# A change to a kernel

A Trainium2 kernel in raw Bass. Each change is traced through the code before it is run; then its result is given, and at the end why.

## The inputs

From the reference program:

~~~python
kernel_name = 'mk_flamingo_gated_d1_seqx_r4_4de3cc'
~~~

The reference program's inputs, by name, type and shape:

~~~text
x: float32 [16, 256, 512]
ctx_2048: float32 [16, 256, 512]
g_xattn: float32 [1]
g_ffn: float32 [1]
L0_xattn_Wh: float32 [4, 128, 128]
L0_xattn_wg_w: float32 [512, 512]
L0_xattn_wo_w: float32 [512, 512]
L0_xattn_gn_gamma: float32 [512]
L0_xattn_gn_beta: float32 [512]
L0_ffn_gate_w: float32 [8, 512]
L0_ffn_expert_gate: float32 [8, 352, 512]
L0_ffn_expert_up: float32 [8, 352, 512]
L0_ffn_expert_down: float32 [8, 512, 352]
L0_ffn_shared_gate: float32 [704, 512]
L0_ffn_shared_up: float32 [704, 512]
L0_ffn_shared_down: float32 [512, 704]
~~~

## The kernel

This version passes the check below. Parts that the changes do not touch are left out, as marked.

~~~python
import numpy as np
import concourse.bass as bass
from concourse import mybir
from contextlib import ExitStack
F32, F32R, BF16, I32 = mybir.dt.float32, mybir.dt.float32r, mybir.dt.bfloat16, mybir.dt.int32
ALU = mybir.AluOpType
ACT = mybir.ActivationFunctionType
AX = mybir.AxisListType
P = 128
B, S, DIM = 16, 256, 512
H, HD = 4, 128
NT = B * S // P
KC = DIM // P
# ... lines 14 to 48 left out
    return (P, 2 * INT) if c < KC else (min(P, INT - (c - KC) * P), DIM)
def chunk_in_dram(io, x, c):
    return io["gu_chunk"](x, c) if c < KC else io["down_chunk"](x, c - KC, chunk_shape(c)[0])
def scores_stage(nc, io, keep):
    ctx = ExitStack()
    with ctx:
        def sb(name, shape, dt):
            return ctx.enter_context(nc.sbuf_tensor(name, shape, dt))
        def pb(name, shape):
            return ctx.enter_context(nc.psum_tensor(name, shape, F32))
        def sem(name):
            return ctx.enter_context(nc.semaphore(name))
        ident, at_hi, at_lo, gates = keep["ident"], keep["at_hi"], keep["at_lo"], keep["gates"]
        x_in = sb("x_in", [P, 2, 2, DIM], F32)
        xn = sb("xn", [P, 2, 2, DIM], F32)
        xt_hi = sb("xt_hi", [P, 2, 2, KC, P], F32R)
        xt_lo = sb("xt_lo", [P, 2, 2, KC, P], F32R)
        ct_in = sb("ct_in", [P, 2, H, S], F32)
        ct_hi = sb("ct_hi", [P, 2, H, S], F32R)
# ... lines 68 to 74 stand in the diff
        g_lo = sb("g_lo", [P, H, HD], F32R)
        wht = sb("wht", [P, H, HD], F32)
        zeros = sb("zeros", [P, DIM], BF16)
        stats = sb("stats", [P, 2, 2, 6], F32)
        mv = sb("mv", [P, 2, 2, 2], F32)
        sd = sb("sd", [P, 2, 2], F32)
        rstd = sb("rstd", [P, 2, 2], F32)
        eps = sb("eps", [P, 1], F32)
        decay = sb("decay", [P, 3, DIM], F32)
        wg_in = sb("wg_in", [P, KC, DIM], F32)
        masked = wg_in
        stage = sb("stage", [P, 2, 2 * INT], F32)
        parts = sb("parts", [P, 2, 2, 2 * INT], BF16)
        s_ps = pb("s_ps", [P, 3, DIM])
        t_ps = pb("t_ps", [P, 2, DIM])
        q_ps = pb("q_ps", [P, 2, DIM])
        w_ps = pb("w_ps", [P, DIM])
# ... lines 92 to 98 stand in the diff
        xt_made, xt_high, xt_low = sem("xt_made"), sem("xt_high"), sem("xt_low")
        q_made, q_high, q_low = sem("q_made"), sem("q_high"), sem("q_low")
# ... lines 101 to 107 stand in the diff
        block = ctx.enter_context(nc.Block())
        def bank(t, i):
            return t[:, i, :]
        def a_part(t, i):
            return t[:, 2 * i:2 * i + 2, 0, :] if i < 2 else t[:, :, 1, P:S]
        def masked_part(i):
# ... lines 114 to 123 stand in the diff
                    sp.dma_start(x_in[:, k, :, :], io["x_batch"](b)).then_inc(x_loaded[k], 16)
# ... lines 125 to 143 stand in the diff
                act.activation(sd[:, k, :], mv[:, k, :, 1], ACT.Sqrt, bias=eps[:, 0:1]).then_inc(sd_ready, 1)
            def xt_high_part(b, k):
                for q in range(2):
                    act.wait_ge(xt_made, 2 * b + q + 1)
                    wait(act, gate_made, 2 * b - 2)
                    act.activation(xt_hi[:, k, q, :, :], bank(t_ps, q).rearrange("p (k t) -> p k t", k=KC),
                                   ACT.Copy).then_inc(xt_high, 1)
            def ct_high_part(b, k):
                act.wait_ge(ct_loaded[k], 16 * (b // 2) + 16 if isinstance(b, int) else (b - k) * 8 + 16)
                wait(act, s_added, b - 1)
                act.activation(ct_hi[:, k, :, :], ct_in[:, k, :, :], ACT.Copy).then_inc(ct_high, 1)
            def gate_out(b, q):
                act.wait_ge(gate_made, 2 * b + q + 1)
                wait(act, gate_store[q], 16 * b)
                act.activation(w_out[:, q, :], w_ps[:, :], ACT.Relu).then_inc(gate_relu, 1)
                act.wait_ge(gate_relu, 2 * b + q + 1)
                act.dma_start(io["gate_tile"](b, q), w_out[:, q, :]).then_inc(gate_store[q], 16)
# ... lines 161 to 171 stand in the diff
                    for n in ("wh", "c_in"):
                        high = keep[{"wh": "wh_hi", "c_in": "c_hi"}[n]]
                        flat = [t[:, :, :] if n == "wh" else t[:, :, :, :] for t in (high, keep[n])]
                        act.activation(flat[0], flat[1], ACT.Copy).then_inc(mix_high, 1)
                for i in range(2):
                    act.wait_ge(q_made, 2 * b + i + 1)
                    wait(act, s_added, b)
                    act.activation(q_hi[:, 2 * i:2 * i + 2, :], bank(q_ps, i).rearrange("p (h s) -> p h s", h=2),
                                   ACT.Copy).then_inc(q_high, 1)
                if is_between(b, 0, B - 1):
                    xt_high_part(b + 1, 1 - k)
                    ct_high_part(b + 1, 1 - k)
                if is_between(b, 0, B - 2):
                    root(b + 2, k)
                if isinstance(b, int) and b == B - 1:
                    gate_out(B - 2, 1)
                else:
                    gate_out(b, 0)
# ... lines 190 to 195 stand in the diff
            gate_out(B - 1, 0)
            for i in range(3):
                act.wait_ge(a_ready, i + 1)
                act.activation(a_part(at_hi, i), masked_part(i), ACT.Copy).then_inc(a_high, 1)
            gate_out(B - 1, 1)
        @block.vector
        def _(dve):
            links = [0]
            def link(ins):
                links[0] += 1
                ins.then_inc(chain, 1)
                dve.wait_ge(chain, links[0])
            dve.memset(eps[:, :], LN_EPS).then_inc(eps_set, 1)
            dve.memset(zeros[:, :], 0.0).then_inc(zero_set, 1)
            def moments(b, k, n):
                dve.wait_ge(x_loaded[k], (b - k) * 8 + 16)
                for q in range(2):
                    ins = dve.bn_stats(stats[:, k, q, :], x_in[:, k, q, :])
# ... lines 214 to 220 left out
                dve.reciprocal(rstd[:, k, :], sd[:, k, :]).then_inc(chain, 1)
                dve.wait_ge(chain, n + 2)
                wait(dve, xt_made, 2 * b - 2)
                for q in range(2):
                    ins = dve.tensor_scalar(xn[:, k, q, :], x_in[:, k, q, :], mv[:, k, q, 0:1],
                                            rstd[:, k, q:q + 1], ALU.subtract, ALU.mult)
                ins.then_inc(xn_ready, 1)
            def xt_low_part(b, k):
                for q in range(2):
                    dve.wait_ge(xt_high, 2 * b + q + 1)
                    dve.tensor_tensor(xt_lo[:, k, q, :, :], bank(t_ps, q).rearrange("p (k t) -> p k t", k=KC),
                                      xt_hi[:, k, q, :, :].bitcast(F32), ALU.subtract).then_inc(xt_low, 1)
            def ct_low_part(b, k):
                dve.wait_ge(ct_high, b + 1)
                dve.tensor_tensor(ct_lo[:, k, :, :], ct_in[:, k, :, :], ct_hi[:, k, :, :].bitcast(F32),
                                  ALU.subtract).then_inc(ct_low, 1)
            moments(0, 0, 0)
            normalise(0, 0, 0)
# ... lines 239 to 251 stand in the diff
                for i in range(2):
                    dve.wait_ge(q_high, 2 * b + i + 1)
                    dve.tensor_tensor(q_lo[:, 2 * i:2 * i + 2, :], bank(q_ps, i).rearrange("p (h s) -> p h s", h=2),
                                      q_hi[:, 2 * i:2 * i + 2, :].bitcast(F32), ALU.subtract).then_inc(q_low, 1)
                if is_between(b, 0, B - 1):
                    xt_low_part(b + 1, 1 - k)
                    ct_low_part(b + 1, 1 - k)
                if is_between(b, 0, B - 2):
                    normalise(b + 2, k, 2 * b + 4)
                if isinstance(b, int) and b == B - 2:
                    dve.wait_ge(mix_high, 2)
                    dve.tensor_tensor(keep["wh_lo"][:, :, :], keep["wh"][:, :, :], keep["wh_hi"][:, :, :].bitcast(F32),
                                      ALU.subtract)
                    for n in range(2):
                        dve.tensor_tensor(keep["c_lo"][:, n, :, :], keep["c_in"][:, n, :, :],
                                          keep["c_hi"][:, n, :, :].bitcast(F32), ALU.subtract)
            pairs(dve, B, 2, step)
            links[0] = 2 * B
            dve.wait_ge(decay_loaded, 16)
            for i in range(3):
                m = masked[:, i, :]
                dve.wait_ge(s_abs, i + 1)
                link(dve.tensor_tensor(m, m, decay[:, i, :], ALU.mult))
                dve.tensor_scalar(m, m, 1.0, None, ALU.max).then_inc(a_ready, 1)
            for i in range(3):
                dve.wait_ge(a_high, i + 1)
                dve.tensor_tensor(a_part(at_lo, i), masked_part(i), a_part(at_hi, i).bitcast(F32),
                                  ALU.subtract).then_inc(a_split, 1)
        @block.gpsimd
        def _(pool):
            links = [0]
            def link(ins):
                links[0] += 1
                ins.then_inc(pool_chain, 1)
                pool.wait_ge(pool_chain, links[0])
            pool.memset(at_hi[:, :, 1, 0:P].bitcast(F32), 1.0).then_inc(upper_set, 1)
            pool.memset(at_lo[:, :, 1, 0:P].bitcast(F32), 0.0).then_inc(upper_set, 1)
# ... lines 289 to 295 stand in the diff
            pe.wait_ge(zero_set, 1)
            for i in range(3):
                pe.matmul(bank(s_ps, i), zeros[:, 0:P], zeros[:, :], start=True, stop=False, skip_group_check=True)
            def turn(b, k):
                pe.wait_ge(xn_ready, b + 1)
                for q in range(2):
                    wait(pe, xt_low, 2 * b + q - 1)
                    for c in range(KC):
                        mm = pe.transpose(t_ps[:, q, c * P:(c + 1) * P], xn[:, k, q, c * P:(c + 1) * P], ident[:, :])
                    mm.then_inc(xt_made, 1)
            def gate(b, k, q):
                wait(pe, gate_relu, 2 * b + q)
                for c in range(KC):
                    for n, (a, w) in enumerate(((xt_hi, wg_hi), (xt_hi, wg_lo), (xt_lo, wg_hi))):
# ... lines 310 to 315 stand in the diff
                pe.wait_ge(xt_high, 2 * b + 2)
                pe.wait_ge(xt_low, 2 * b + 2)
                for i in range(2):
                    wait(pe, q_low, 2 * b + i - 1)
                    for h in (2 * i, 2 * i + 1):
                        out = q_ps[:, i, (h % 2) * S:(h % 2 + 1) * S]
                        for n, (g, a) in enumerate(((g_hi, xt_hi), (g_hi, xt_lo), (g_lo, xt_hi))):
                            mm = pe.matmul(out, g[:, h, :], a[:, k, :, h, :], start=(n == 0), stop=(n == 2))
                    mm.then_inc(q_made, 1)
                if is_between(b, 0, B - 1):
                    turn(b + 1, 1 - k)
                if isinstance(b, int) and b == 0:
                    pe.wait_ge(wg_split, 1)
                if isinstance(b, int) and b == B - 1:
                    gate(B - 2, 1 - k, 1)
                else:
                    gate(b, k, 0)
                pe.wait_ge(q_high, 2 * b + 2)
# ... lines 334 to 348 left out
def shared_weights(pool, io, keep, stage, parts, stage_loaded, parts_store, link):
    wu, wd = (keep["shu_hi"], keep["shu_lo"]), (keep["shd_hi"], keep["shd_lo"])
# ... lines 351 to 380 left out
def mix_stage(nc, io, keep):
    ctx = ExitStack()
    with ctx:
        def sb(name, shape, dt):
            return ctx.enter_context(nc.sbuf_tensor(name, shape, dt))
        def pb(name, shape):
            return ctx.enter_context(nc.psum_tensor(name, shape, F32))
        def sem(name):
            return ctx.enter_context(nc.semaphore(name))
        ident, at_hi, at_lo, gates, logits = (keep[n] for n in ("ident", "at_hi", "at_lo", "gates", "logits"))
# ... lines 391 to 399 left out
        xn = sb("xn2", [P, 2, DIM], F32)
        xt = sb("xt_f", [P, 2, DIM], F32)
        xt16 = sb("xt16", [P, 2, 2, DIM], BF16)
        c_in, c_hi, c_lo, wh_hi, wh_lo = (keep[n] for n in ("c_in", "c_hi", "c_lo", "wh_hi", "wh_lo"))
# ... lines 404 to 415 left out
        x_rstd = sb("x_rstd", [P, 2, 2], F32)
        eps = sb("eps2", [P, 2], F32)
        u_ps = pb("u_ps", [P, 2, DIM])
        o_ps = pb("o_ps", [P, 2, DIM])
        t_ps = pb("t2_ps", [P, 2, DIM])
        y_ps = pb("y_ps", [P, 2, DIM])
        def two(name):
            return [sem(name + "0"), sem(name + "1")]
        wo_in = sem("wo_in")
        consts_in, weights_high, weights_split, eps_set = (
            sem("consts2_in"), sem("weights_high"), sem("weights_split"), sem("eps2_set"))
        c_loaded, x_loaded, w_loaded = two("c_loaded"), two("x2_loaded"), two("w_loaded")
        c_high, c_low, u_made, u_high, u_low = (sem("c_high"), sem("c_low"), sem("u_made"), sem("u_high"), sem("u_low"))
        o_made, o_var, o_root, o_scale, n_ready, z_ready = (
            sem("o_made"), sem("o_var"), sem("o_root"), sem("o_scale"), sem("n_ready"), sem("z_ready"))
        zt_made, zt_high, zt_low, y_made, x1_ready = (
            sem("zt_made"), sem("zt_high"), sem("zt_low"), sem("y_made"), sem("x1_ready"))
        x_var, x_root, x_scale, xn_ready = sem("x_var"), sem("x_root"), sem("x_scale"), sem("xn2_ready")
# ... lines 434 to 440 stand in the diff
                step(b, b % 2)
            with e.Fori(0, (B - 6) // 2) as i:
                step(2 * i + 4, 0)
                step(2 * i + 5, 1)
            for b in range(B - 2, B + 2):
                step(b, b % 2)
        @block.sync
        def _(sp):
            sp.dma_start(wo[:, :, :], io["wo"]).then_inc(wo_in, 16)
            sp.dma_start(wr[:, :, :], io["wr"]).then_inc(consts_in, 16)
# ... lines 451 to 456 stand in the diff
                sp.dma_start(io["x1_tile"](b, q), x1[:, q, :]).then_inc(x1_store[q], 16)
                sp.dma_start(io["xn_tile"](b, q), xn[:, q, :]).then_inc(xn_store[q], 16)
            def step(b, k):
                if is_between(b, 0, B - 1):
                    wait(sp, z_ready, 2 * b)
                    sp.dma_start(w_in[:, 1 - k, :, :], io["gate_batch"](b + 1)).then_inc(w_loaded[1 - k], 16)
                if is_between(b, 0, B):
                    wait(sp, x1_ready, 2 * b - 2)
                    sp.dma_start(x_in[:, k, :, :], io["x_batch"](b)).then_inc(x_loaded[k], 16)
# ... lines 466 to 471 stand in the diff
                        sp.wait_ge(xt_low, 2 * (b - 2) + q + 1)
                        sp.dma_start(io["xt_tile"](b - 2, q), xt16[:, q, :, :]).then_inc(xt_store[q], 16)
# ... lines 474 to 483 stand in the diff
            def c_high_part(b, k):
                act.wait_ge(c_loaded[k], (b - k) * 8)
                wait(act, u_made, 2 * b - 2)
                act.activation(c_hi[:, k, :, :], c_in[:, k, :, :], ACT.Copy).then_inc(c_high, 1)
            def u_high_part(b):
                for i in range(2):
                    act.wait_ge(u_made, 2 * b + i + 1)
                    wait(act, o_made, 2 * b)
                    act.activation(u_hi[:, 2 * i:2 * i + 2, :], u_ps[:, i, :].rearrange("p (h s) -> p h s", h=2),
                                   ACT.Copy).then_inc(u_high, 1)
            def norm_o(b, q):
                act.wait_ge(o_var, 2 * b + q + 1)
                act.activation(o_sd[:, q:q + 1], o_mv[:, q, 1:2], ACT.Sqrt, bias=eps[:, 1:2]).then_inc(o_root, 1)
                act.wait_ge(o_scale, 2 * b + q + 1)
                wait(act, z_ready, 2 * b + q - 1)
                act.activation(nrm[:, q, :], o_ps[:, q, :], ACT.Identity, bias=o_rstd[:, q, 1:2],
                               scale=o_rstd[:, q, 0:1]).then_inc(n_ready, 1)
            def norm_x(b, q):
# ... lines 502 to 505 left out
                wait(act, xn_store[q], 16 * b)
# ... lines 507 to 511 left out
            def step(b, k):
# ... lines 513 to 530 left out
                if is_between(b - 2, 0, B):
                    for q in range(2):
                        act.wait_ge(xt_copied, 2 * (b - 2) + q + 1)
                        wait(act, xt_store[q], 16 * (b - 2))
# ... lines 535 to 541 left out
        def _(dve):
# ... lines 543 to 557 left out
            def residual(b, q, n):
                dve.wait_ge(y_made, 2 * b + q + 1)
                dve.wait_ge(x_loaded[kof(b, q)], xcount(b))
                wait(dve, x1_store[q], 16 * b)
                wait(dve, xn_ready, 2 * b + q - 1)
                dve.scalar_tensor_tensor(out=x1[:, q, :], in0=y_ps[:, q, :], scalar=gates[:, 2:3],
# ... lines 564 to 625 left out
        def _(pool):
            def c_low_part(b, k):
                pool.wait_ge(c_high, b - 1)
                pool.tensor_tensor(c_lo[:, k, :, :], c_in[:, k, :, :], c_hi[:, k, :, :].bitcast(F32),
                                   ALU.subtract).then_inc(c_low, 1)
            pool.wait_ge(consts_in, 96)
            def step(b, k):
                if is_between(b, 0, B):
                    for q in range(2):
                        i = 2 * b + q
                        pool.wait_ge(n_ready, i + 1)
                        pool.tensor_tensor(nrm[:, q, :], nrm[:, q, :], affine[:, 0, :], ALU.mult).then_inc(pool_chain, 1)
                        pool.wait_ge(pool_chain, 2 * i + 1)
                        pool.tensor_tensor(nrm[:, q, :], nrm[:, q, :], affine[:, 1, :], ALU.add).then_inc(pool_chain, 1)
                        pool.wait_ge(pool_chain, 2 * i + 2)
                        pool.wait_ge(w_loaded[k], (b - k) * 8 + 16)
                        wait(pool, zt_made, i - 3)
                        pool.tensor_tensor(z[:, k, q, :], nrm[:, q, :], w_in[:, k, q, :], ALU.mult).then_inc(z_ready, 1)
                if is_between(b, 0, B - 2):
                    c_low_part(b + 2, k)
# ... lines 646 to 652 stand in the diff
                for i in range(2):
                    wait(pe, u_low, 2 * b + i - 1)
                    for h in (2 * i, 2 * i + 1):
                        n = 0
                        for kt in range(2):
                            for c, a in ((c_hi, at_hi), (c_hi, at_lo), (c_lo, at_hi)):
                                mm = pe.matmul(u_ps[:, i, (h % 2) * S:(h % 2 + 1) * S], c[:, k, kt, h * HD:(h + 1) * HD],
                                               a[:, h, kt, :], start=(n == 0), stop=(n == 5))
                                n += 1
                    mm.then_inc(u_made, 1)
            attend(0, 0)
            def step(b, k):
                if is_between(b, 0, B):
                    pe.wait_ge(u_high, 2 * b + 2)
                    pe.wait_ge(u_low, 2 * b + 2)
                    for q in range(2):
                        wait(pe, n_ready, 2 * b + q - 1)
                        for h in range(H):
# ... lines 671 to 680 left out
                        mm.then_inc(zt_made, 1)
                if is_between(b, 0, B - 1):
                    attend(b + 1, 1 - k)
                if is_between(b - 2, 0, B):
                    for q in range(2):
                        pe.wait_ge(xn_ready, 2 * (b - 2) + q + 1)
                        wait(pe, r_kept, 2 * (b - 3) + q + 1)
                        for c in range(KC):
                            mm = pe.transpose(t_ps[:, q, c * P:(c + 1) * P], xn[:, q, c * P:(c + 1) * P], ident[:, :])
                        mm.then_inc(xt_made, 1)
                if isinstance(b, int) and b == 1:
                    pe.wait_ge(weights_split, 1)
                if is_between(b - 1, 0, B):
                    for q in range(2):
                        pe.wait_ge(zt_low, 2 * (b - 1) + q + 1)
                        pe.wait_ge(zt_high, 2 * (b - 1) + q + 1)
                        for c in range(KC):
                            for n, (a, w) in enumerate(((zt_hi, wo_hi), (zt_hi, wo_lo), (zt_lo, wo_hi))):
# ... lines 699 to 704 stand in the diff
                        for c in range(KC):
                            mm = pe.matmul(t_ps[:, q, 0:E], xt[:, q, c * P:(c + 1) * P], wr[:, c, :], start=(c == 0),
                                           stop=(c == KC - 1))
                        mm.then_inc(r_made, 1)
            batches(pe, step)
def ffn_stage(nc, io, keep):
    ctx = ExitStack()
    with ctx:
        def sb(name, shape, dt):
            return ctx.enter_context(nc.sbuf_tensor(name, shape, dt))
        def pb(name, shape):
            return ctx.enter_context(nc.psum_tensor(name, shape, F32))
        def sem(name):
            return ctx.enter_context(nc.semaphore(name))
        def two(name):
            return [sem(name + "0"), sem(name + "1")]
        ident, gates, logits = keep["ident"], keep["gates"], keep["logits"]
        shu = (keep["shu_hi"], keep["shu_lo"])
        shd = (keep["shd_hi"], keep["shd_lo"])
        ex = sb("ex", [P, E, EXW], BF16)
        xt, tri, ones, iota, token = (keep[n] for n in ("xt_parts", "tri", "ones", "iota", "token"))
# ... lines 726 to 748 left out
        before = pool_row[:, 1, 0:NT * E].rearrange("p (t e) -> p t e", e=E)
# ... lines 750 to 760 left out
        pool_zero, first_loaded = sem("pool_zero"), sem("first_loaded")
# ... lines 762 to 764 left out
        put_done = two("put_done")
        chunk_loaded = [sem(f"chunk_loaded{i}") for i in range(3)]
        chunk_high, chunk_low = sem("chunk_high"), sem("chunk_low")
        xt_loaded, acc_loaded, acc_store = keep["xt_loaded"], two("acc_loaded"), two("acc_store")
# ... lines 769 to 771 left out
        xg_loaded, xe_made, xe_high, xe_low, y_store = two("xg_loaded"), sem("xe_made"), sem("xe_high"), sem("xe_low"), two("y_store")
        y_loaded, row_loaded, out_store = ([sem(f"{n}{k}") for k in range(3)] for n in ("y_loaded", "row_loaded", "out_store"))
        row_ready = sem("row_ready")
        block = ctx.enter_context(nc.Block())
# ... lines 776 to 796 left out
        def inside(t, late, d):
            return not isinstance(t, int) or (TA if late else 0) <= t + d < (NT if late else TA)
# ... lines 799 to 806 left out
        def _(sp):
            def load_xt(t, k, late):
                if late and isinstance(t, int) and t < TA + 2:
                    sp.wait_ge(gu_made, UA + NJ - 1 + t - TA)
                else:
                    wait(sp, gu_made, unit_of(t, late) - 2)
                sp.dma_start(xt[:, k, :, :], io["xt_row"](t)).then_inc(xt_loaded[k], 16)
            def load_acc(t, k):
                wait(sp, acc_store[k], (t - k) * 8)
                sp.dma_start(acc[:, k, :], io["x1_row"](t)).then_inc(acc_loaded[k], 16)
            def store_acc(t, k):
                sp.wait_ge(acc_ready, t + 1)
                sp.dma_start(io["acc_row"](t), acc[:, k, :]).then_inc(acc_store[k], 16)
            def load_row(m, k):
                wait(sp, row_ready, m - 2)
                sp.dma_start(row_in[:, k, :], io["acc_row"](m)).then_inc(row_loaded[k], 16)
            def store_out(m, k):
                sp.wait_ge(row_ready, m + 1)
                sp.dma_start(io["out_row"](m), out_row[:, k, :]).then_inc(out_store[k], 16)
            def load_chunk(y, c):
# ... lines 827 to 841 stand in the diff
                        load_chunk(y + k, c)
            for t in range(2):
                early(t, t % 2, 0)
            with sp.Fori(0, (TA - 4) // 2) as i:
                early(2 * i + 2, 0, i + 1)
                early(2 * i + 3, 1, i + 1)
            for t in range(TA - 2, TA):
                early(t, t % 2, t // 2)
            store_acc(TA - 1, 1)
            def routed(j, k):
                if isinstance(j, int) and j == NJ - 2:
                    load_xt(TA, 0, True)
                    load_acc(TA, 0)
                if isinstance(j, int) and j == NJ - 1:
                    load_xt(TA + 1, 1, True)
                sp.wait_ge(y_ready, j + 1)
                sp.dma_start(io["y_rows"](j), y_out[:, k, :]).then_inc(y_store[k], 16)
            pairs(sp, NJ, 2, routed)
            def late(i):
                t = 2 * i + TA
                if inside(t, True, 1) and not (isinstance(i, int) and i == 0):
                    load_xt(t + 1, 1, True)
                if inside(t, True, -1):
# ... lines 865 to 868 left out
                if inside(t, True, -1):
                    store_acc(t - 1, 1)
                load_acc(t + 1, 1)
                if inside(t, True, 2):
                    load_xt(t + 2, 0, True)
                if inside(t, True, -1):
                    store_out(3 * i - 1, 2)
                load_row(3 * i + 2, 2)
                if inside(t, True, 2):
                    store_acc(t, 0)
                    load_acc(t + 2, 0)
# ... lines 880 to 885 left out
        def _(act):
# ... lines 887 to 912 left out
            def shared(t, k, late, y=None):
# ... lines 914 to 924 left out
                if inside(t, late, 1):
# ... lines 926 to 962 left out
        def _(dve):
# ... lines 964 to 990 left out
            def weights():
# ... lines 992 to 997 left out
                link(dve.tensor_scalar(den, den, gates[:, 3:4], None, ALU.mult))
# ... lines 999 to 1041 left out
            def acc_of(t, k, late):
                dve.wait_ge(down_made, unit_of(t, late) + 2)
                dve.wait_ge(acc_loaded[k], (t - k) * 8 + 16)
                dve.scalar_tensor_tensor(out=acc[:, k, :], in0=y_ps[:, k, :], scalar=gates[:, 3:4], in1=acc[:, k, :],
# ... lines 1046 to 1054 left out
            def shared(t, k, late, y=None):
# ... lines 1056 to 1068 left out
                if inside(t, late, -1):
                    acc_of(t - 1, 1 - k, late)
                if inside(t, late, 1):
# ... lines 1072 to 1112 left out
                    combine(3 * i - 1, 2, i - 1)
                shared(2 * i + TA + 1, 1, True)
                combine(3 * i, 0, i)
                combine(3 * i + 1, 1, i)
            pairs(dve, NJ, 2, routed)
            h_of(unit_of(TA, True), 0)
            late_pairs(dve, late)
            done = 3 * (NT - TA) // 2 - 1
            combine(done, 2, done // 3)
            combine(NT - 2, (NT - 2) % 3, (NT - 2) // 3, acc[:, 0, :])
            acc_of(NT - 1, 1, True)
            combine(NT - 1, (NT - 1) % 3, (NT - 1) // 3, acc[:, 1, :])
        @block.gpsimd
        def _(pool):
            links = [0]
            def link(ins):
                links[0] += 1
                ins.then_inc(pool_zero, 1)
                pool.wait_ge(pool_zero, links[0])
            link(pool.memset(slot_token[:, :], 0))
            pool.dma_start(io["table"], slot_token[:, :]).then_inc(table_clear, 16)
            link(pool.memset(ex[PAD:P, :, EXW - 2 * DIM:EXW], 0.0))
            pool.wait_ge(table_clear, 16)
            pool.wait_ge(slots_ready, 1)
            def put(i, k):
                wait(pool, put_done[k], 64 * ((i - k) // 2) if isinstance(i, int) else (i - k) * 32)
                two_tiles = slice(2 * i, 2 * i + 2) if isinstance(i, int) else bass.ds(2 * i, 2)
                pool.tensor_copy(put_at[:, k, :, :], table_at[:, :, two_tiles]).then_inc(staged, 1)
                pool.tensor_copy(put_token[:, k, :], token[:, two_tiles]).then_inc(staged, 1)
                wait_alone(pool, staged, 2 * i + 2, passed)
                for r in range(2):
                    for q in range(2):
                        pool.indirect_dma_start(io["table_cells"], bass.IndirectOffsetOnAxis(ap=put_at[:, k, r, q:q + 1], axis=0),
                                                put_token[:, k, q:q + 1], None).then_inc(put_done[k], 16)
            pairs(pool, NT // 2, 2, put)
            def fetch(j, k):
                wait(pool, xe_made, j - 1)
                pool.tensor_copy(get_at[:, k, 0:1], slot_token[:, j:j + 1] if isinstance(j, int)
                                 else slot_token[:, bass.ds(j, 1)]).then_inc(staged, 1)
                wait_alone(pool, staged, NT + j + 1, passed)
                pool.indirect_dma_start(xg[:, k, :], None, io["xn_rows"],
                                        bass.IndirectOffsetOnAxis(ap=get_at[:, k, 0:1], axis=0)).then_inc(xg_loaded[k], 16)
            for k in range(2):
# ... lines 1156 to 1161 stand in the diff
            def collect(m, k):
                wait(pool, row_ready, m - 2)
                pool.tensor_copy(get_at[:, k, :], slot[:, :, m] if isinstance(m, int)
                                 else slot[:, :, bass.ds(m, 1)].rearrange("p r a -> p (r a)")).then_inc(staged, 1)
                wait_alone(pool, staged, NT + NJ + m + 1, passed)
                for r in range(2):
                    pool.indirect_dma_start(y_in[:, k, r, :], None, io["y_all"],
                                            bass.IndirectOffsetOnAxis(ap=get_at[:, k, r:r + 1], axis=0)).then_inc(y_loaded[k], 16)
            for m in range(3):
                collect(m, m)
            with pool.Fori(0, NT // 3 - 1) as i:
                for k in range(3):
                    collect(3 * i + 3 + k, k)
            for m in range(NT // 3 * 3, NT):
                collect(m, m % 3)
        @block.tensor
        def _(pe):
            PARTS = ((0, 0), (0, 1), (1, 0))
# ... lines 1180 to 1211 left out
            def shared(t, k, late):
# ... lines 1213 to 1218 left out
                if inside(t, late, -1):
                    down(u - 1, 1, 1 - k, down_shared(1), False, True)
                if inside(t, late, 1):
                    pe.wait_ge(xt_loaded[1 - k], (t + 1 - (1 - k)) * 8 + 16)
# ... lines 1223 to 1239 left out
            pe.wait_ge(xt_loaded[0], 16)
# ... lines 1241 to 1278 left out
            pe.wait_ge(xt_loaded[0], 16 * (TA // 2 + 1))
# ... lines 1280 to 1282 left out
def build(nc, a, out):
# ... lines 1284 to 1289 left out
    ctx_rows = a["ctx"].rearrange("b (q p) c -> p b q c", p=P)
# ... lines 1291 to 1303 left out
    io = {
        "wht": a["wht"], "ident": a["ident"], "gates": a["gates"], "wg": a["wg"], "decay": a["decay"],
# ... lines 1306 to 1315 left out
        "xt_tile": lambda b, q: pick(scratch["xt_s"], 2 * b + q, "a p r c -> (a p) r c"),
        "xt_row": lambda t: pick(scratch["xt_s"], t, "a p r c -> (a p) r c"),
        "x1_row": lambda t: pick(scratch["x1_s"], t, "a p c -> (a p) c"),
        "acc_row": lambda t: pick(scratch["acc_s"], t, "a p c -> (a p) c"),
        "out_row": lambda t: pick(out_tiles, t, "a p c -> (a p) c"),
        "y_rows": lambda j: pick(scratch["y_s"].rearrange("(j p) c -> j p c", p=P), j, "a p c -> (a p) c"),
        "y_all": scratch["y_s"], "xn_rows": scratch["xn_s"],
        "table": scratch["table_s"].rearrange("(p j) o -> p (j o)", p=P), "table_cells": scratch["table_s"],
        "first_parts": first_parts,
        "first": scratch["first_s"],
        "gu_chunk": lambda x, c: pick(a["gu"], x, "a p c n -> (a p) c n")[:, c, :],
        "down_chunk": lambda x, i, n: pick(a["down"], x, "a i c -> (a i) c")[i * P:i * P + n, :],
    }
    with ExitStack() as ctx:
        def sb(name, shape, dt):
            return ctx.enter_context(nc.sbuf_tensor(name, shape, dt))
        keep = {
            "ident": sb("ident", [P, P], F32), "gates": sb("gates", [P, 4], F32), "logits": sb("logits", [P, NT, E], F32),
            "shu_hi": sb("shu_hi", [P, 2, KC, 2 * INT], BF16), "shu_lo": sb("shu_lo", [P, 2, KC, 2 * INT], BF16),
# ... lines 1335 to 1342 stand in the diff
                keep[n] = two.enter_context(nc.sbuf_tensor(n, [P, H, HD], dt))
            for n in ("at_hi", "at_lo"):
                keep[n] = two.enter_context(nc.sbuf_tensor(n, [P, H, 2, S], F32R))
            scores_stage(nc, io, keep)
            mix_stage(nc, io, keep)
        ffn_stage(nc, io, keep)
def shape_constants():
    gam = (1.0 - 2.0 ** (-5.0 - np.arange(H, dtype=np.float32))).astype(np.float32)
    idx = np.arange(S, dtype=np.float32)
    expo = idx[None, :] - idx[:, None]
    d = np.where(expo[None] <= 0, gam[:, None, None] ** expo[None], 0.0).astype(np.float32)
    d = d / np.sqrt(d.sum(axis=-1))[:, None, :] / np.float32(np.sqrt(HD))
    dt = d.transpose(2, 0, 1)
    decay = np.concatenate([dt[0:P, 0:2].reshape(P, -1), dt[0:P, 2:4].reshape(P, -1), dt[P:S, :, P:S].reshape(P, -1)], 1)
    iota = np.concatenate([np.arange(E), np.arange(NJ)])
    return {
        "ident": np.eye(P, dtype=np.float32), "tri": np.triu(np.ones((P, P), np.float32), 1),
        "ones": np.ones((P, P), np.float32), "decay": decay.reshape(P, 3, DIM).astype(np.float32),
        "iota": np.broadcast_to(iota.astype(np.float32), (P, E + NJ)),
        "token": (np.arange(NT)[None, :] * P + np.arange(P)[:, None]).astype(np.int32)}
def kernel(x, ctx_2048, g_xattn, g_ffn, L0_xattn_Wh, L0_xattn_wg_w, L0_xattn_wo_w, L0_xattn_gn_gamma,
# ... lines 1364 to 1369 left out
    ctx = np.asarray(ctx_2048)
# ... lines 1371 to 1376 left out
    arrays = {
        "x": np.asarray(x), "ctx": ctx, "ctx_t": ctx.reshape(B, S, H, HD).transpose(0, 2, 3, 1),
        "gates": np.broadcast_to(np.concatenate([np.asarray(g_xattn), np.asarray(g_ffn)]), (P, 2)),
        "wht": wh.transpose(2, 0, 1), "wh": wh.transpose(1, 0, 2), "wg": rows(L0_xattn_wg_w), "wo": rows(L0_xattn_wo_w),
# ... lines 1381 to 1391 left out
~~~

## The check

Each version is built for the chip and then run in the instruction-level simulator with its race detector on. The run must end, and the outputs must be finite and agree with the reference within bounds. A version can fail by a data race, a semaphore race, a deadlock, NaN or inf, wrong values, a read of memory that it has not written, or a refusal by the build. The simulator fills memory that was never written with NaN and refuses most reads of bytes that still belong to an earlier tile.

## Change 1, to the kernel above

~~~diff
--- before.py
+++ after.py
@@ -68,7 +68,7 @@
         ct_lo = sb("ct_lo", [P, 2, H, S], F32R)
         q_hi = sb("q_hi", [P, H, S], F32R)
         q_lo = sb("q_lo", [P, H, S], F32R)
-        w_out = sb("w_out", [P, 2, DIM], F32)
+        w_out = keep["w_out"]
         wg_hi = sb("wg_hi", [P, KC, DIM], F32R)
         wg_lo = sb("wg_lo", [P, KC, DIM], F32R)
         g_hi = sb("g_hi", [P, H, HD], F32R)
@@ -92,7 +92,7 @@
         consts_in, wg_loaded, decay_loaded = sem("consts_in"), sem("wg_loaded"), sem("decay_loaded")
         x_loaded = [sem("x_loaded0"), sem("x_loaded1")]
         ct_loaded = [sem("ct_loaded0"), sem("ct_loaded1")]
-        gate_store = [sem("gate_store0"), sem("gate_store1")]
+        gate_store = keep["gate_store"]
         g_made, g_high, g_split = sem("g_made"), sem("g_high"), sem("g_split")
         wg_high, wg_split, eps_set, zero_set = sem("wg_high"), sem("wg_split"), sem("eps_set"), sem("zero_set")
         chain, var_ready, sd_ready, xn_ready = sem("chain"), sem("var_ready"), sem("sd_ready"), sem("xn_ready")
@@ -101,7 +101,7 @@
         ct_high, ct_low = sem("ct_high"), sem("ct_low")
         gate_made, gate_relu, s_added = sem("gate_made"), sem("gate_relu"), sem("s_added")
         a_ready, a_high, upper_set = sem("a_ready"), sem("a_high"), sem("upper_set")
-        s_abs, a_split, mix_loaded, mix_high = sem("s_abs"), sem("a_split"), sem("mix_loaded"), sem("mix_high")
+        gates_loaded, wht_loaded, s_abs, a_split, mix_loaded, mix_high = sem("gates_loaded"), sem("wht_loaded"), sem("s_abs"), sem("a_split"), sem("mix_loaded"), sem("mix_high")
         stage_loaded = [sem("stage_loaded0"), sem("stage_loaded1")]
         parts_store = [sem("parts_store0"), sem("parts_store1")]
         pool_chain, tanh_done, passed = sem("pool_chain"), sem("tanh_done"), sem("passed")
@@ -114,10 +114,10 @@
             return masked[:, i, :].rearrange("p (h s) -> p h s", h=2 if i < 2 else H)
         @block.sync
         def _(sp):
+            sp.dma_start(wht[:, :, :], io["wht"]).then_inc(wht_loaded, 16)
             sp.dma_start(x_in[:, 0, :, :], io["x_batch"](0)).then_inc(x_loaded[0], 16)
-            sp.dma_start(wht[:, :, :], io["wht"]).then_inc(consts_in, 16)
             sp.dma_start(ident[:, :], io["ident"]).then_inc(consts_in, 16)
-            sp.dma_start(gates[:, 0:2], io["gates"]).then_inc(consts_in, 16)
+            sp.dma_start(wg_in[:, :, :], io["wg"]).then_inc(wg_loaded, 16)
             def step(b, k):
                 if not (isinstance(b, int) and b == 0):
                     wait(sp, xn_ready, b - 1)
@@ -125,19 +125,15 @@
                 wait(sp, ct_low, b - 1)
                 sp.dma_start(ct_in[:, k, :, :], io["ct_batch"](b)).then_inc(ct_loaded[k], 16)
                 if isinstance(b, int) and b == 0:
-                    sp.dma_start(wg_in[:, :, :], io["wg"]).then_inc(wg_loaded, 16)
+                    sp.dma_start(gates[:, 0:2], io["gates"]).then_inc(gates_loaded, 16)
                 if isinstance(b, int) and b == 1:
                     sp.dma_start(decay[:, :, :], io["decay"]).then_inc(decay_loaded, 16)
                     sp.dma_start(keep["wh"][:, :, :], io["wh"]).then_inc(mix_loaded, 16)
                     for n in range(2):
                         sp.dma_start(keep["c_in"][:, n, :, :], io["c_batch"](n)).then_inc(mix_loaded, 16)
             pairs(sp, B, 2, step)
-            for q in range(2):
-                sp.wait_ge(gate_store[q], 16 * B)
         @block.scalar
         def _(act):
-            act.wait_ge(consts_in, 48)
-            act.activation(gates[:, 2:4], gates[:, 0:2], ACT.Tanh).then_inc(tanh_done, 1)
             act.wait_ge(eps_set, 1)
             def root(b, k):
                 act.wait_ge(var_ready, b + 1)
@@ -161,11 +157,11 @@
             root(0, 0)
             act.wait_ge(g_made, 1)
             act.activation(g_hi[:, :, :], bank(q_ps, 0).rearrange("p (h d) -> p h d", h=H), ACT.Copy).then_inc(g_high, 1)
-            ct_high_part(0, 0)
             xt_high_part(0, 0)
             root(1, 1)
             act.wait_ge(wg_loaded, 16)
             act.activation(wg_hi[:, :, :], wg_in[:, :, :], ACT.Copy).then_inc(wg_high, 1)
+            ct_high_part(0, 0)
             def step(b, k):
                 if isinstance(b, int) and b == B - 2:
                     act.wait_ge(mix_loaded, 48)
@@ -190,6 +186,8 @@
                 if not isinstance(b, int) or b < B - 2:
                     gate_out(b, 1)
             pairs(act, B, 2, step)
+            act.wait_ge(gates_loaded, 16)
+            act.activation(gates[:, 2:4], gates[:, 0:2], ACT.Tanh).then_inc(tanh_done, 1)
             act.wait_ge(s_added, B)
             for i in range(3):
                 act.activation(masked[:, i, :], bank(s_ps, i), ACT.Abs).then_inc(s_abs, 1)
@@ -239,13 +237,13 @@
             dve.wait_ge(g_high, 1)
             dve.tensor_tensor(g_lo[:, :, :], bank(q_ps, 0).rearrange("p (h d) -> p h d", h=H),
                               g_hi[:, :, :].bitcast(F32), ALU.subtract).then_inc(g_split, 1)
-            ct_low_part(0, 0)
             xt_low_part(0, 0)
             moments(1, 1, 2)
             normalise(1, 1, 2)
             dve.wait_ge(wg_high, 1)
             dve.tensor_tensor(wg_lo[:, :, :], wg_in[:, :, :], wg_hi[:, :, :].bitcast(F32),
                               ALU.subtract).then_inc(wg_split, 1)
+            ct_low_part(0, 0)
             def step(b, k):
                 if is_between(b, 0, B - 2):
                     moments(b + 2, k, 2 * b + 4)
@@ -289,7 +287,7 @@
             shared_weights(pool, io, keep, stage, parts, stage_loaded, parts_store, link)
         @block.tensor
         def _(pe):
-            pe.wait_ge(consts_in, 48)
+            pe.wait_ge(wht_loaded, 16)
             for h in range(H):
                 mm = pe.matmul(q_ps[:, 0, h * HD:(h + 1) * HD], wht[:, h, :], wht[:, h, :], start=True, stop=True)
             mm.then_inc(g_made, 1)
@@ -310,6 +308,7 @@
                         mm = pe.matmul(w_ps[:, :], a[:, k, q, c, :], w[:, c, :], start=(c == 0 and n == 0),
                                        stop=(c == KC - 1 and n == 2))
                 mm.then_inc(gate_made, 1)
+            pe.wait_ge(consts_in, 16)
             turn(0, 0)
             pe.wait_ge(g_split, 1)
             def step(b, k):
@@ -434,7 +433,7 @@
         xt_made, xt_copied, xt_high, xt_low = sem("xt2_made"), sem("xt_copied"), sem("xt2_high"), sem("xt2_low")
         r_made, r_kept, chain, pool_chain = sem("r_made"), sem("r_kept"), sem("chain2"), sem("pool_chain2")
         passed = sem("passed2")
-        x1_store, xn_store, xt_store = two("x1_store"), two("xn_store"), two("xt_store")
+        x1_store, xn_store, xt_store = (keep[n] for n in ("x1_store", "xn_store", "xt_store"))
         block = ctx.enter_context(nc.Block())
         def batches(e, step):
             for b in range(4):
@@ -451,6 +450,8 @@
             sp.dma_start(affine[:, :, :], io["affine"]).then_inc(consts_in, 16)
             for n in ("tri", "ones", "iota", "token"):
                 sp.dma_start(keep[n][:, :], io[n]).then_inc(consts_in, 16)
+            for q in range(2):
+                sp.wait_ge(keep["gate_store"][q], 16 * B)
             sp.dma_start(w_in[:, 0, :, :], io["gate_batch"](0)).then_inc(w_loaded[0], 16)
             def stores(b, q):
                 sp.wait_ge(xn_ready, 2 * b + q + 1)
@@ -466,6 +467,9 @@
                 if is_between(b, 0, B - 2):
                     wait(sp, c_low, b - 1)
                     sp.dma_start(c_in[:, k, :, :], io["c_batch"](b + 2)).then_inc(c_loaded[k], 16)
+                if isinstance(b, int) and b == B:
+                    sp.wait_ge(xt_store[0], 16 * (B - 3))
+                    sp.dma_start(keep["xt_parts"][:, 0, :, :], io["xt_row"](0)).then_inc(keep["xt_loaded"][0], 16)
                 if is_between(b - 2, 0, B):
                     stores(b - 2, 1)
                     for q in range(2):
@@ -474,10 +478,6 @@
                 if is_between(b - 1, 0, B):
                     stores(b - 1, 0)
             batches(sp, step)
-            sp.wait_ge(xt_store[0], 16 * B)
-            sp.dma_start(keep["xt_parts"][:, 0, :, :], io["xt_row"](0)).then_inc(keep["xt_loaded"][0], 16)
-            for s in x1_store + xn_store + xt_store:
-                sp.wait_ge(s, 16 * B)
         @block.scalar
         def _(act):
             act.wait_ge(eps_set, 2)
@@ -646,7 +646,6 @@
             batches(pool, step)
         @block.tensor
         def _(pe):
-            pe.wait_ge(consts_in, 96)
             def attend(b, k):
                 wait(pe, c_high, b - 1)
                 wait(pe, c_low, b - 1)
@@ -699,6 +698,8 @@
                                 mm = pe.matmul(y_ps[:, q, :], a[:, q, c, :], w[:, c, :], start=(c == 0 and n == 0),
                                                stop=(c == KC - 1 and n == 2))
                         mm.then_inc(y_made, 1)
+                if isinstance(b, int) and b == 2:
+                    pe.wait_ge(consts_in, 96)
                 if is_between(b - 2, 0, B):
                     for q in range(2):
                         pe.wait_ge(xt_copied, 2 * (b - 2) + q + 1)
@@ -827,15 +828,18 @@
                 buf, dram, _, _ = chunk(y, c)
                 wait(sp, chunk_low, NC * y + (c - 2 if c > 2 else 0))
                 sp.dma_start(buf, dram).then_inc(chunk_loaded[c % 3], 16)
-            load_acc(0, 0)
+            for s in keep["x1_store"] + keep["xn_store"] + keep["xt_store"]:
+                sp.wait_ge(s, 16 * B)
             for c in range(3):
                 load_chunk(0, c)
+            load_xt(1, 1, False)
+            load_acc(0, 0)
             def early(t, k, y):
-                if inside(t, False, 1):
-                    load_xt(t + 1, 1 - k, False)
                 load_chunk(y, 6 if k else 3)
                 if inside(t, False, -1):
                     store_acc(t - 1, 1 - k)
+                if inside(t, False, 2):
+                    load_xt(t + 2, k, False)
                 if inside(t, False, 1):
                     load_acc(t + 1, 1 - k)
                     for c in (0, 1, 2) if k else (4, 5):
@@ -1156,6 +1160,8 @@
                 pool.wait_ge(put_done[k], 64 * (NT // 4))
             pool.dma_start(slot_token[:, :], io["table"]).then_inc(table_loaded, 16)
             pool.wait_ge(table_loaded, 16)
+            for s in keep["xn_store"]:
+                pool.wait_ge(s, 16 * B)
             pairs(pool, NJ, 2, fetch)
             for s in y_store:
                 pool.wait_ge(s, 8 * NJ)
@@ -1335,8 +1341,10 @@
             "shd_hi": sb("shd_hi", [P, 2, IC, DIM], BF16), "shd_lo": sb("shd_lo", [P, 2, IC, DIM], BF16),
             "xt_parts": sb("xt_parts", [P, 2, 2, DIM], BF16), "tri": sb("tri", [P, P], F32), "ones": sb("ones", [P, P], F32),
             "iota": sb("iota", [P, E + NJ], F32), "token": sb("token", [P, NT], I32),
-            "xt_loaded": [ctx.enter_context(nc.semaphore(f"xt_loaded{k}")) for k in range(2)]}
+            **{n: [ctx.enter_context(nc.semaphore(f"{n}{k}")) for k in range(2)]
+               for n in ("gate_store", "x1_store", "xn_store", "xt_store", "xt_loaded")}}
         with ExitStack() as two:
+            keep["w_out"] = two.enter_context(nc.sbuf_tensor("w_out", [P, 2, DIM], F32))
             for n, dt in (("c_in", F32), ("c_hi", F32R), ("c_lo", F32R)):
                 keep[n] = two.enter_context(nc.sbuf_tensor(n, [P, 2, 2, DIM], dt))
             for n, dt in (("wh", F32), ("wh_hi", F32R), ("wh_lo", F32R)):
~~~

### Trace

1. Hunks in order.
- `w_out` and `gate_store` come from `keep`; `gates_loaded` and `wht_loaded` are new.
- Scores sync: `wht` goes first on its own semaphore, `wg_in` moves up, `gates` is loaded in trip 0, and the final `gate_store` waits go.
- Scores scalar: Tanh moves behind `pairs`; `ct_high_part(0, 0)` follows `wg_high`. Vector: `ct_low_part(0, 0)` follows `wg_split`.
- Scores tensor: waits on `wht_loaded`, then on `consts_in` 16 before `turn`.
- Mix: three store semaphore pairs come from `keep`; sync waits on `gate_store` before `w_in`; the `xt_row(0)` load moves into step B; the final store waits go; tensor's `consts_in` 96 wait moves to step 2.
- FFN: sync waits on all the stores first and loads `xt` two tiles ahead; gpsimd waits on `xn_store` before `fetch`.
- `build`: `w_out` is in `two`, the semaphores in the outer context.

2. Scores constants. `consts_in` now has one increment, the `ident` load. The tensor wait of 16 stands before `turn(0, 0)`, the first reader of `ident`. The g matmuls read only `wht`, covered by `wht_loaded` 16. No printed wait for 48 on `consts_in` remains. Tanh reads `gates[:, 0:2]` behind `gates_loaded` 16, and the printed readers of `gates[:, 2:4]` are in later stages. A waiter on `tanh_done` is not among the printed lines.

3. Can the reordered prologue deadlock? Sync issues wht, x(0), ident, wg, then trip 0 gives ct(0) and gates, and trip 1 gives x(1), with waits of -1 or 0. Trip 2 needs `xn_ready` 1 and `ct_low` 1. Scalar runs root 0, g_high, xt_high(0), root 1, wg_high, ct_high(0). Vector runs g_split, xt_low(0), moments and normalise 1, wg_split, ct_low(0). Root 1 needs moments(1), which needs x(1) only, and xt_high(0) needs `turn(0)`. Nothing ahead of ct_low(0) needs ct(2) or x(2), so trip 2 is released. The score matmuls are behind both ct splits, whose counts are unchanged.

4. Gate stores across the stage boundary. Up to two DMAs from `w_out` may be in flight when mix begins. `w_out` is allocated first in `two`, which spans both stages, so no mix tensor takes its bytes. The read `io["gate_batch"](0)` follows `sp.wait_ge(keep["gate_store"][q], 16 * B)` for both q, that is 256 each. With 16 stores per q this is the full count, and later `gate_batch` loads follow on the same sequencer. The 4 KiB that now live through mix cannot be totalled, as many allocations are left out.

5. Mix tensor wait. `attend` uses c and at. The first transposes use `ident`, loaded in scores. `wr` is first read by the `t_ps[:, q, 0:E]` matmul for b - 2 = 0, directly behind the new wait. Increments: wr, affine and four tables, 6 x 16 = 96. The output projection has its own `weights_split` wait. The tables are not read by tensor before FFN.

6. Does `xt_store[0]` 16 * (B - 3) = 208 prove that tile 0 has landed? Before step 16 sync has issued stores 0 to 13 on slot 0, 14 in all, 13 of which must have landed. Two DMAs in flight on one semaphore would make the count ambiguous: the Trainium skill, DMA: Bandwidth & Descriptors, warns that a later DMA's early increments can fill an earlier one's count. Scalar, however, has `wait(act, xt_store[q], 16 * (b - 2))` ahead of refilling `xt16[:, q]`, and the sync store waits on `xt_low`, which follows that fill. Store 13 is therefore issued only after 208 is reached, so 208 comes from stores 0 to 12 alone. Tile 0 has landed, and `xt_parts` is a lasting tensor with no other printed user in mix.

7. FFN reads of DRAM. Sync waits 256 on all six semaphores before `load_xt(1, 1, False)`, `load_acc(0, 0)` and the chunks. Each slot gets one store per batch, 16 in all, so 256 is complete. Gpsimd's gather of `xn_rows` runs on another sequencer and has its own two waits. Tensor reads xt tile 0 behind `xt_loaded[0]` 16, incremented by the mix load.

8. The `xt` prefetch. `unit_of` is not printed, but `acc_of` waits on `unit_of + 2` and `down(u - 1, 1, 1 - k, ...)` shows two units per tile, so tile t has units 2t and 2t + 1. `load_xt(t + 2, k)` waits on `gu_made` 2t + 2, both units of tile t done: slot k is free. Trip 0 loads tile 2 after `gu_made` 2; trip TA - 3, the last in the loop, loads TA - 1; trips TA - 2 and TA - 1 load none. With tile 1 loaded ahead, each tile is loaded once and the slot counts hold.

9. Can that wait stall sync ahead of something tile t needs? In an even trip, chunk 3 is issued before it and chunks 4, 5 after; in an odd trip, chunk 6 before and the next 0, 1, 2 after. Tile t + 1's xt came from the previous trip. `store_acc(t - 1)` waits on down work of tile t - 1 and on acc(t - 1), loaded earlier. A cycle would need the scalar or vector shared body to demand chunk 4 or 5 before the even tile's gu can finish, or the next 0, 1, 2 before the odd tile's gu can finish; those bodies are left out. The loading pattern, 3 issued first in the even trip and 6 first in the odd, suits chunks 0 to 3 and 4 to 6 per tile, so no cycle shows.

10. Removed final waits in mix. The last stores from `x1`, `xn` and `xt16` may still be reading SBUF when FFN begins, and these tensors are mix-local, so FFN tensors take their bytes. The sync chunk loads, and scalar and vector work on those chunks, stand behind the new waits. Not behind them, among others, are gpsimd's `memset(slot_token)` and `memset(ex[PAD:P, :, EXW - 2 * DIM:EXW])`, and vector's h of tile 0. Do these bytes coincide? `ex` begins where `w_out` began. From there w_out 4 KiB, c 24, wh 6 and at 16 make 50 KiB before the first mix tensor. Then come left-out tensors, then `xn2`, `xt_f`, `xt16` at 4 KiB each. The memset touches only the last 2 KiB of each expert's part of `ex`, whose stride is not printed. An overlap can be neither shown nor excluded.

11. Weighing. Semaphore counts, first reads and DRAM orders close. The riskiest new accesses are the `xt_row(0)` load, closed by scalar's `wait(act, xt_store[q], 16 * (b - 2))`, and the early FFN writes over mix buffers, which no printed line closes and no printed address makes a fault. A pass is forecast, with a data race through that reuse as the main alternative.

Verdict before the run: it passes the check (chance of passing: 64 in 100).

### Result

The version failed with a data race.

~~~text
RaceCondition: Single-core race (core 0)
WRITE(ex) without proper synchronization with prior op READ(xn2) that updates xn_store1 to 256, but this WRITE only waited on xn_store1 >= 240. The prior op is SDMA packets on HWDGE queue of SP (qSPDynamicHW) engines 0,1,2,3,4,5,6,7,8,9,10,11,12,13,14,15 (#187 on engine 0).
Prior Instruction I-1546 :  SP DMACopy out=[dt.float32@xn_s_set+2031616:[[512, 128], [1, 512]]] in=[dt.float32@xn2_set+512:[[1024, 128], [1, 512]]] queue=qSPDynamicHW mode=Copy oob_is_err=True cce_op=AluOpType.bypass single_packet=False ant_dge_precooked=True  update:S[xn_store1]+=16
Current Instruction I-5557 :  PL Memset out=[dt.bfloat16@ex_set+6692352:[[69632, 32], [8704, 8], [1, 1024]]] mode=Const constant=0  update:S[pool_zero]++1
~~~

## Trying a fix

Step 10 left this overlap open. The message settles it: the gpsimd `memset(ex[PAD:P, :, EXW - 2 * DIM:EXW])` writes bytes of `xn2` slot 1 with only 240 of `xn_store1` known, while the last store brings 256. Gpsimd needs all six full store counts before its first write.

~~~diff
--- before.py
+++ after.py
@@ -1134,4 +1134,6 @@
                 ins.then_inc(pool_zero, 1)
                 pool.wait_ge(pool_zero, links[0])
+            for s in keep["x1_store"] + keep["xn_store"] + keep["xt_store"]:
+                pool.wait_ge(s, 16 * B)
             link(pool.memset(slot_token[:, :], 0))
             pool.dma_start(io["table"], slot_token[:, :]).then_inc(table_clear, 16)
@@ -1161,6 +1163,4 @@
             pool.dma_start(slot_token[:, :], io["table"]).then_inc(table_loaded, 16)
             pool.wait_ge(table_loaded, 16)
-            for s in keep["xn_store"]:
-                pool.wait_ge(s, 16 * B)
             pairs(pool, NJ, 2, fetch)
             for s in y_store:
~~~

Gpsimd now waits for 256 on all six semaphores before either memset. All these stores are already issued by the mix block, so the waits cannot deadlock, and the moved `xn_store` waits still precede `fetch`. The remaining risk is an early vector or scalar write in a left-out line. By the message `ex` spans 136 KiB, so their other FFN tensors likely lie beyond the three store sources. A pass is more likely than a second race. Chance of passing: 79 in 100.

The patched version passed the check.

The run confirms that full store counts ahead of the `ex` memset end the reported race; the patched version was not run on a chip. The patch cures the fault, with more order than the message asks for: "before its first write" is too strong, as only the `ex` memset was reported. The `slot_token` memset and table clear give up their overlap with the last stores. Where other FFN tensors lie is a guess at left-out lines.

## Why change 1 failed

A store's source bytes may be overwritten by a compute instruction such as this memset only once the store is known to be complete, which its full completion count shows; the Trainium skill's DMA page says that only this count means the transfer is done. Before the change, mix's sync queue waited for every store before the stage ended. FFN's new sync waits do not hold gpsimd. On a chip the late store could send zeros into `xn_s`; harm is possible, not run.

The trace in hindsight. Step 10 reached the place and named the pair, then closed with "An overlap can be neither shown nor excluded", and step 11 turned that into a pass. The assumption was that without addresses the reuse counts as harmless.

The printed code showed more. `ex` is FFN's first printed allocation, and starts where the `two` tensors began, with the mix tensors behind them. The write repeats in every expert's part of `ex`, so it touches the reused region at several places rather than at one. The deleted loop was the only printed full-count wait covering all those stores before the stage ended. The stride of `ex` and the address of `xn2` rest on left-out lines, so this made an overlap a serious risk without proving it. The message supplies the stride: 17408 bytes per part, with 2 KiB windows from 15 KiB, thus 66 to 68 KiB and so on, beyond the 50 KiB that step 10 added correctly.

Step 7 covered only the DRAM reads. Steps 4, 6 and 8 recount correctly.

To carry over. When a stage's final DMA waits move to one queue of the next stage, list the SBUF writes of every other engine there that nothing yet orders behind those waits, not only each engine's first, and require the full store count before any that reuses the old source buffers. Here the racing `ex` memset was gpsimd's second write.
